# Graph convolution, two graph-attention layers and a feed-forward block with layer norms

A Trainium2 kernel in raw Bass, and a series of changes to it. Each change is traced through the code, then its result is given.

A setup block loads the weights and adjacency, builds masks, transposes and power-of-two scales, and splits the weights into fp16 high and low parts. The main block loops over batches on five engines: a normalised graph convolution first, then attention layer 1 (8 quads of four heads) and layer 2 (2 quads of four row tiles), then a feed-forward block and a last norm. In attention the vector engine fills four `xr` slots and computes row maxima, the scalar engine applies Relu and Exp, gpsimd adds in between, and the tensor engine transposes the result and multiplies it with the values into PSUM. `segment` runs the four engines other than sync through the same skewed quads, with `live` cutting off the ends. Semaphores with running counts order the engines, and some start with a seed equal to the number of free slots.

## The inputs

The reference program's inputs, by name, type and shape:

~~~text
x: float32 [8, 1024, 256]
adj: int32 [1024, 1024]
L0_gnn_W: float32 [256, 512]
L0_gnn_b: float32 [256]
L1_gnn_W_heads: float32 [4, 256, 256]
L1_gnn_a_heads: float32 [4, 512]
L1_gnn_W_out: float32 [1024, 256]
L1_gnn_a_out: float32 [512]
L1_gnn_w1: float32 [256, 256]
L1_gnn_b1: float32 [256]
L1_gnn_w2: float32 [256, 256]
L1_gnn_b2: float32 [256]
L1_gnn_ln_gamma: float32 [256]
L1_gnn_ln_beta: float32 [256]
~~~

## The kernel

This version passes the check below.

~~~python
from contextlib import ExitStack
import concourse.bass as bass
from concourse import mybir
ALU = mybir.AluOpType
ACT = mybir.ActivationFunctionType
F32, F16, BF16, I32 = mybir.dt.float32, mybir.dt.float16, mybir.dt.bfloat16, mybir.dt.int32
AX = mybir.AxisListType.X
P = 128
LN_EPS = 1e-5
ALPHA = 0.01
UNIT = 2.0 ** -7
LIN = ALPHA / UNIT
STEP = (1.0 - ALPHA) / UNIT
RATIO = (1.0 - ALPHA) / ALPHA
MASKED = -(2.0 ** 100)
LN_LOG = 11
W_LOG = 13
LN_SCALE = 2.0 ** LN_LOG
WH_LOG = 15 - 4
VAL_SCALE = 2.0 ** (WH_LOG - LN_LOG - W_LOG)
VALO_SCALE = 2.0 ** (6 - WH_LOG - W_LOG)
X_SLOTS = 4
PAIR = 2
def build(nc, x, adj, w0, b0, w_heads, a_heads, w_out, a_out, w1, b1, w2, b2, gamma, beta, out):
    B, N, F = x.shape
    H = w_heads.shape[0]
    T = N // P
    KF = F // P
    HF = H * F
    KH = HF // P
    V = F + 2
    NF = 2 * H
    assert H == 4 and T == 8 and KF == 2 and HF == N
    QUADS = {1: T, 2: T // 4}
    UB = 4 * (QUADS[1] + QUADS[2])
    QB = QUADS[1] + QUADS[2]
    DMA = 16
    with ExitStack() as ctx:
        def sb(name, shape, dt, stack=ctx):
            return stack.enter_context(nc.sbuf_tensor(name, shape, dt))
        def sem(name):
            return ctx.enter_context(nc.semaphore(name))
        mask_add = sb("mask_add", [P, T * N], BF16)
        adjT = sb("adjT", [P, T, N], F16)
        diag_deg = sb("diag_deg", [P, T, P], F16)
        deg = sb("deg", [P, T], F32)
        w0T = sb("w0T", [P, 2 * KF, F], F32)
        wh_hi = sb("wh_hi", [P, KF, HF + NF], F16)
        wh_lo = sb("wh_lo", [P, KF, HF + NF], F16)
        wo_hi = sb("wo_hi", [P, KH, V], F16)
        wo_lo = sb("wo_lo", [P, KH, V], F16)
        w1_sb = sb("w1_sb", [P, KF, F], F32)
        w2_sb = sb("w2_sb", [P, KF, F], F32)
        b1_col = sb("b1_col", [P, KF], F32)
        b0_bc = sb("b0_bc", [P, F], F32)
        b2_bc = sb("b2_bc", [P, F], F32)
        gamma_bc = sb("gamma_bc", [P, F], F32)
        beta_bc = sb("beta_bc", [P, F], F32)
        ident = sb("ident", [P, P], F32)
        ident16 = sb("ident16", [P, P], F16)
        ones = sb("ones", [P, P], F32)
        half_neg = sb("half_neg", [P, T], F32)
        sc = sb("sc", [P, 16], F32)
        S_WH, S_WO, S_WA, S_WAO, S_F, S_H, S_HINV, S_OINV, S_FO, S_F1, S_F2, S_FO1, S_FO2 = range(13)
        def scale(i):
            return sc[:, i:i + 1]
        psum = [ctx.enter_context(nc.psum_tensor(f"ps{i}", [P, 1024], F32)) for i in range(4)]
        psA, psB, psC, psD = psum
        with ExitStack() as tmp:
            adj_i = sb("adj_i", [P, T, N], I32, tmp)
            adj16 = sb("adj16", [P, T, N], F16, tmp)
            w0_sb = sb("w0_sb", [P, KF, 2 * F], F32, tmp)
            whf = sb("whf", [P, KF, H, F], F32, tmp)
            wof = sb("wof", [P, KH, F], F32, tmp)
            ah_bc = sb("ah_bc", [P, H, 2, F], F32, tmp)
            ao_bc = sb("ao_bc", [P, 2, F], F32, tmp)
            waf = sb("waf", [P, KF, 2, H], F32, tmp)
            wao = sb("wao", [P, KH, 2], F32, tmp)
            sq = sb("sq", [P, KF * HF], F32, tmp)
            sqo = sb("sqo", [P, KH * F], F32, tmp)
            sqa = sb("sqa", [P, 32], F32, tmp)
            nsq = sb("nsq", [P, 4], F32, tmp)
            ei = sb("ei", [P, 4], I32, tmp)
            ki = sb("ki", [P, 4], I32, tmp)
            kf = sb("kf", [P, 4], F32, tmp)
            ksum = sb("ksum", [P, 2], F32, tmp)
            ebits = sb("ebits", [P, 16], F32, tmp)
            eint = sb("eint", [P, 16], I32, tmp)
            adj_in, w_in, a_in, c_in = sem("adj_in"), sem("w_in"), sem("a_in"), sem("c_in")
            zero_done, ident_done = sem("zero_done"), sem("ident_done")
            adj16_done, sq_done, norm_done = sem("adj16_done"), sem("sq_done"), sem("norm_done")
            at_done, at_copied, w0t_done = sem("at_done"), sem("at_copied"), sem("w0t_done")
            setup_dve = sem("setup_dve")
            with nc.Block() as block:
                @block.sync
                def _(sp):
                    sp.dma_start(adj_i[:, 0:T // 2, :], adj[0:N // 2, :].rearrange("(t p) j -> p t j", p=P)).then_inc(adj_in, DMA)
                    sp.dma_start(adj_i[:, T // 2:T, :], adj[N // 2:N, :].rearrange("(t p) j -> p t j", p=P)).then_inc(adj_in, DMA)
                    sp.dma_start(b0_bc[:, :], b0.partition_broadcast(P)).then_inc(c_in, DMA)
                    sp.dma_start(b2_bc[:, :], b2.partition_broadcast(P)).then_inc(c_in, DMA)
                    sp.dma_start(gamma_bc[:, :], gamma.partition_broadcast(P)).then_inc(c_in, DMA)
                    sp.dma_start(beta_bc[:, :], beta.partition_broadcast(P)).then_inc(c_in, DMA)
                    sp.dma_start(b1_col[:, :], b1.rearrange("(k p) -> p k", p=P), allow_slow_non_contiguous=True).then_inc(c_in, DMA)
                    sp.dma_start(w1_sb[:, :, :], w1.rearrange("(k p) n -> p k n", p=P)).then_inc(c_in, DMA)
                    sp.dma_start(w2_sb[:, :, :], w2.rearrange("(k p) n -> p k n", p=P)).then_inc(c_in, DMA)
                    sp.wait_ge(c_in, 7 * DMA)
                @block.scalar
                def _(act):
                    for k in range(KF):
                        act.dma_start(whf[:, k, :, :], w_heads[:, k * P:(k + 1) * P, :].rearrange("h p f -> p h f")).then_inc(w_in, DMA)
                    act.dma_start(wof[:, :, :], w_out.rearrange("(k p) n -> p k n", p=P)).then_inc(w_in, DMA)
                    act.dma_start(w0_sb[:, :, :], w0.rearrange("(k p) n -> p k n", p=P)).then_inc(w_in, DMA)
                    act.dma_start(ah_bc[:, :, :, :].rearrange("p h c f -> p (h c f)"), a_heads.rearrange("h c -> (h c)").partition_broadcast(P)).then_inc(a_in, DMA)
                    act.dma_start(ao_bc[:, :, :].rearrange("p c f -> p (c f)"), a_out.partition_broadcast(P)).then_inc(a_in, DMA)
                    for jt in range(T):
                        act.wait_ge(at_done, jt + 1)
                        nc.scalar.activation(adjT[:, jt, :], psum[jt % 2][:, 0:N // 2].bitcast(F16), ACT.Copy).then_inc(at_copied, 1)
                    act.wait_ge(w0t_done, 1)
                    nc.scalar.activation(w0T[:, :, :].rearrange("p k n -> p (k n)"), psC[:, :], ACT.Copy).then_inc(at_copied, 1)
                @block.gpsimd
                def _(pool):
                    nc.gpsimd.memset(ident[:, :], 0.0).then_inc(zero_done, 1)
                    nc.gpsimd.memset(ident16[:, :], 0.0).then_inc(zero_done, 1)
                    nc.gpsimd.memset(half_neg[:, :], -0.5)
                    nc.gpsimd.memset(ones[:, :], 1.0)
                    pool.wait_ge(zero_done, 2)
                    for m in (ident, ident16):
                        nc.gpsimd.affine_select(out=m[:, :], in_=m[:, :], compare_op=ALU.not_equal, fill=1.0, base=0,
                                                pattern=[[-1, P]], channel_multiplier=1).then_inc(ident_done, 1)
                @block.vector
                def _(dve):
                    chain = [0]
                    def link(instruction):
                        chain[0] += 1
                        instruction.then_inc(setup_dve, 1)
                        dve.wait_ge(setup_dve, chain[0])
                    for half in range(2):
                        t0 = half * T // 2
                        dve.wait_ge(adj_in, 2 * DMA)
                        nc.vector.tensor_copy(adj16[:, t0:t0 + T // 2, :], adj_i[:, t0:t0 + T // 2, :]).then_inc(adj16_done, 1)
                    dve.wait_ge(adj16_done, 2)
                    nc.vector.tensor_scalar(mask_add[:, :], adj16[:, :, :].rearrange("p t j -> p (t j)"), 0.0, MASKED, ALU.is_le, ALU.mult)
                    link(nc.vector.reduce_sum(deg[:, :], adj16[:, :, :], axis=AX))
                    dve.wait_ge(w_in, 4 * DMA)
                    dve.wait_ge(a_in, 2 * DMA)
                    for c in range(2):
                        for k in range(KF):
                            for h in range(H):
                                link(nc.vector.tensor_tensor_reduce(out=sq[:, 0:F], in0=whf[:, k, h, :], in1=ah_bc[:, h, c, :], scale=1.0, scalar=0.0,
                                                                    op0=ALU.mult, op1=ALU.add, accum_out=waf[:, k, c, h:h + 1]))
                        for k in range(KH):
                            link(nc.vector.tensor_tensor_reduce(out=sq[:, 0:F], in0=wof[:, k, :], in1=ao_bc[:, c, :], scale=1.0, scalar=0.0,
                                                                op0=ALU.mult, op1=ALU.add, accum_out=wao[:, k, c:c + 1]))
                    whf_flat = whf[:, :, :, :].rearrange("p k h f -> p (k h f)")
                    wof_flat = wof[:, :, :].rearrange("p k f -> p (k f)")
                    waf_flat = waf[:, :, :, :].rearrange("p k c h -> p (k c h)")
                    wao_flat = wao[:, :, :].rearrange("p k c -> p (k c)")
                    nc.vector.tensor_tensor(sq[:, :], whf_flat, whf_flat, ALU.mult)
                    nc.vector.tensor_tensor(sqo[:, :], wof_flat, wof_flat, ALU.mult)
                    nc.vector.tensor_tensor(sqa[:, 0:16], waf_flat, waf_flat, ALU.mult)
                    nc.vector.tensor_tensor(sqa[:, 16:32], wao_flat, wao_flat, ALU.mult).then_inc(sq_done, 1)
                    dve.wait_ge(ident_done, 2)
                    for t in range(T):
                        last = nc.vector.tensor_scalar(diag_deg[:, t, :], ident16[:, :], deg[:, t:t + 1], None, ALU.mult)
                    dve.wait_ge(norm_done, 1)
                    nc.vector.reduce_max(nsq[:, 0:1], psA[:, :], axis=AX)
                    nc.vector.reduce_max(nsq[:, 1:2], psB[:, 0:F], axis=AX)
                    nc.vector.reduce_max(nsq[:, 2:3], psD[:, 0:NF], axis=AX)
                    link(nc.vector.reduce_max(nsq[:, 3:4], psD[:, NF:NF + 2], axis=AX))
                    link(nc.vector.tensor_scalar(ei[:, :], nsq[:, :].bitcast(I32), 23, None, ALU.logical_shift_right))
                    link(nc.vector.tensor_scalar(ei[:, :], ei[:, :], 129.0, None, ALU.add))
                    link(nc.vector.tensor_scalar(ki[:, :], ei[:, :], 1, None, ALU.logical_shift_right))
                    link(nc.vector.tensor_copy(kf[:, :], ki[:, :]))
                    nc.vector.tensor_tensor(ksum[:, 0:1], kf[:, 0:1], kf[:, 1:2], ALU.add)
                    link(nc.vector.tensor_tensor(ksum[:, 1:2], kf[:, 0:1], kf[:, 3:4], ALU.add))
                    link(nc.vector.memset(ebits[:, :], 127.0))
                    nc.vector.tensor_scalar(ebits[:, 0:4], kf[:, 0:4], -1.0, 254.0 + W_LOG, ALU.mult, ALU.add)
                    nc.vector.tensor_scalar(ebits[:, S_F:S_F + 1], kf[:, 2:3], -float(LN_LOG + W_LOG), None, ALU.add)
                    nc.vector.tensor_scalar(ebits[:, S_H:S_H + 1], kf[:, 0:1], -1.0, 254.0 + WH_LOG, ALU.mult, ALU.add)
                    nc.vector.tensor_scalar(ebits[:, S_HINV:S_HINV + 1], kf[:, 0:1], -float(WH_LOG), None, ALU.add)
                    nc.vector.tensor_scalar(ebits[:, S_OINV:S_OINV + 1], ksum[:, 0:1], -127.0 - 6.0, None, ALU.add)
                    link(nc.vector.tensor_scalar(ebits[:, S_FO:S_FO + 1], ksum[:, 1:2], -127.0 - float(WH_LOG + W_LOG), None, ALU.add))
                    link(nc.vector.tensor_scalar(eint[:, :], ebits[:, :], 1.0, 254.0, ALU.max, ALU.min))
                    link(nc.vector.tensor_scalar(sc[:, :].bitcast(I32), eint[:, :], 23, None, ALU.logical_shift_left))
                    nc.vector.tensor_scalar(scale(S_F1), scale(S_F), STEP, None, ALU.mult)
                    nc.vector.tensor_scalar(scale(S_F2), scale(S_F), LIN, None, ALU.mult)
                    nc.vector.tensor_scalar(scale(S_FO1), scale(S_FO), STEP, None, ALU.mult)
                    nc.vector.tensor_scalar(scale(S_FO2), scale(S_FO), LIN, None, ALU.mult)
                    for src, hi, lo, s in (
                        (whf[:, :, :, :].rearrange("p k h f -> p k (h f)"), wh_hi[:, :, 0:HF], wh_lo[:, :, 0:HF], S_WH),
                        (waf[:, :, :, :].rearrange("p k c h -> p k (c h)"), wh_hi[:, :, HF:HF + NF], wh_lo[:, :, HF:HF + NF], S_WA),
                        (wof[:, :, :], wo_hi[:, :, 0:F], wo_lo[:, :, 0:F], S_WO),
                        (wao[:, :, :], wo_hi[:, :, F:V], wo_lo[:, :, F:V], S_WAO),
                    ):
                        link(nc.vector.tensor_scalar(hi, src, scale(s), None, ALU.mult))
                        link(nc.vector.scalar_tensor_tensor(lo, src, scale(s), hi, ALU.mult, ALU.subtract))
                @block.tensor
                def _(pe):
                    pe.wait_ge(ident_done, 2)
                    pe.wait_ge(w_in, 4 * DMA)
                    for k in range(2 * KF):
                        for o in range(KF):
                            last = nc.tensor.transpose(psC[:, k * F + o * P:k * F + (o + 1) * P], w0_sb[:, o, k * P:(k + 1) * P], ident[:, :])
                    last.then_inc(w0t_done, 1)
                    pe.wait_ge(adj16_done, 2)
                    for jt in range(T):
                        if jt >= 2:
                            pe.wait_ge(at_copied, jt - 1)
                        for it in range(T):
                            last = nc.tensor.transpose(psum[jt % 2][:, it * P // 2:(it + 1) * P // 2].bitcast(F16),
                                                       adj16[:, it, jt * P:(jt + 1) * P], ident16[:, :])
                        last.then_inc(at_done, 1)
                    pe.wait_ge(at_copied, T)
                    pe.wait_ge(sq_done, 1)
                    for c in range(2):
                        for k in range(KF):
                            nc.tensor.matmul(psA[:, c * 512:(c + 1) * 512], ones[:, :], sq[:, k * HF + c * 512:k * HF + (c + 1) * 512],
                                             start=k == 0, stop=k == KF - 1)
                    for k in range(KH):
                        nc.tensor.matmul(psB[:, 0:F], ones[:, :], sqo[:, k * F:(k + 1) * F], start=k == 0, stop=k == KH - 1)
                    for k in range(KF):
                        nc.tensor.matmul(psD[:, 0:NF], ones[:, :], sqa[:, k * NF:(k + 1) * NF], start=k == 0, stop=k == KF - 1)
                    for k in range(KH):
                        last = nc.tensor.matmul(psD[:, NF:NF + 2], ones[:, :], sqa[:, 16 + 2 * k:18 + 2 * k], start=k == 0, stop=k == KH - 1)
                    last.then_inc(norm_done, 1)
        xx = sb("xx", [P, T, F], F32)
        yy = sb("yy", [P, T, F], F32)
        hs_hi = sb("hs_hi", [P, 2048], F16)
        hs_lo = sb("hs_lo", [P, 2048], F16)
        cat = sb("cat", [P, 4, N], F32)
        val_hi = sb("val_hi", [P, T, H, V], F16)
        val_lo = sb("val_lo", [P, T, H, V], F16)
        valo_hi = sb("valo_hi", [P, T * V], F16)
        valo_lo = sb("valo_lo", [P, T * V], F16)
        f2o = sb("f2o", [P, N], F32)
        f1h = sb("f1h", [P, T * H], F32)
        f1o = sb("f1o", [P, T], F32)
        f2c = sb("f2c", [P, H], F32)
        f2oc = sb("f2oc", [P, 1], F32)
        shift = sb("shift", [P, (T + 2) * 4], F32)
        mx = sb("mx", [P, 4], F32)
        zt = sb("zt", [P, 2, 4], F32)
        rden = sb("rden", [P, 4], F32)
        stats = sb("stats", [P, T, 6], F32)
        mv = sb("mv", [P, T, 2], F32)
        rstd = sb("rstd", [P, T], F32)
        mask_row = sb("mask_row", [P, N], BF16)
        xr = sb("xr", [P, X_SLOTS, N], F32)
        rr = sb("rr", [P, PAIR, N], F32)
        pr = sb("pr", [P, PAIR, N], F32)
        pt_hi = sb("pt_hi", [P, PAIR, N], F16)
        pt_lo = sb("pt_lo", [P, PAIR, N], F16)
        yq = sb("yq", [P, 4 * F], F32)
        eq = sb("eq", [P, 4 * F], F32)
        ht_hi = sb("ht_hi", [P, KH * P], F16)
        ht_lo = sb("ht_lo", [P, KH * P], F16)
        diag = sb("diag", [P, H, P], F32)
        h0_hi = hs_hi[:, :].rearrange("p (t f) -> p t f", t=T)
        h0_lo = hs_lo[:, :].rearrange("p (t f) -> p t f", t=T)
        h1_hi = hs_hi[:, :].rearrange("p (k n) -> p k n", k=KF)
        h1_lo = hs_lo[:, :].rearrange("p (k n) -> p k n", k=KF)
        o2T, ffT = cat[:, 0:2, :], cat[:, 2:4, :]
        x_in, out_done = sem("x_in"), sem("out_done")
        ones_done = sem("ones_done")
        stats_done, mv_done, rstd_done, yn_done = sem("stats_done"), sem("mv_done"), sem("rstd_done"), sem("yn_done")
        eps_done, pow_done = sem("eps_done"), sem("pow_done")
        h0hi_done, h0_done = sem("h0hi_done"), sem("h0_done")
        z_ps, cat_act, cat_dve = sem("z_ps"), sem("cat_act"), sem("cat_dve")
        x1_ps, x1_done, h1_ps = sem("x1_ps"), sem("x1_done"), sem("h1_ps")
        h1hi_done, h1_done = sem("h1hi_done"), sem("h1_done")
        wh_ps, whhi_done, wh_done = sem("wh_ps"), sem("whhi_done"), sem("wh_done")
        f2c_done, diag_done, bc_ps, f2_ready = sem("f2c_done"), sem("diag_done"), sem("bc_ps"), sem("f2_ready")
        row_done, x_done, zt_done, bias_done = sem("row_done"), sem("x_done"), sem("zt_done"), sem("bias_done")
        r_done, z_done, p_done = sem("r_done"), sem("z_done"), sem("p_done")
        pt_ps, hi_done, lo_done, mm_done = sem("pt_ps"), sem("hi_done"), sem("lo_done"), sem("mm_done")
        rden_done, y_done, exp_done = sem("rden_done"), sem("y_done"), sem("exp_done")
        em1_done, elu_done = sem("em1_done"), sem("elu_done")
        ht_ps, hthi_done, ht_done = sem("ht_ps"), sem("hthi_done"), sem("ht_done")
        proj_ps, valohi_done = sem("proj_ps"), sem("valohi_done")
        o2t_ps, o2t_act, o2t_dve = sem("o2t_ps"), sem("o2t_act"), sem("o2t_dve")
        ff1_ps, ff1_done, ff2_ps = sem("ff1_ps"), sem("ff1_done"), sem("ff2_ps")
        b2_done, beta_done, ffn_done, gam_done, fin_done = sem("b2_done"), sem("beta_done"), sem("ffn_done"), sem("gam_done"), sem("fin_done")
        def segment(eng, b, layer, quad):
            g0 = b * QB + (0 if layer == 1 else QUADS[1])
            nq = QUADS[layer]
            lo, hi = 2, nq - 2
            for q in range(-2, min(lo, nq + 2)):
                quad(g0 + q, q, False)
            if hi > lo:
                with eng.Fori(lo, hi) as l:
                    quad(g0 + l, l, True)
            for q in range(max(lo, hi), nq + 2):
                quad(g0 + q, q, False)
        def live(layer, l, full, d, u=0):
            return full or 0 <= 4 * l + u + d < 4 * QUADS[layer]
        def cols(l, width, size, offset=0):
            return bass.ds(l * width + offset, size)
        held = {e: sem(f"held_{e}") for e in ("pool", "dve")}
        def hold(eng, name, s, value):
            eng.wait_ge(s, value)
            eng.sem_inc(held[name], 1)
        block = ctx.enter_context(nc.Block())
        @block.sync
        def _(sp):
            with sp.Fori(0, B) as b:
                sp.wait_ge(fin_done, b)
                sp.dma_start(xx[:, :, :], x[bass.ds(b, 1), :, :].rearrange("b (t p) f -> p (b t) f", p=P)).then_inc(x_in, DMA)
                sp.wait_ge(fin_done, b + 1)
                sp.dma_start(out[bass.ds(b, 1), :, :].rearrange("b (t p) f -> p (b t) f", p=P), yy[:, :, :]).then_inc(out_done, DMA)
            sp.wait_ge(out_done, B * DMA)
        @block.gpsimd
        def _(pool):
            nc.gpsimd.memset(val_hi[:, :, :, F:V], 1.0)
            nc.gpsimd.memset(valo_hi[:, :].rearrange("p (t v) -> p t v", t=T)[:, :, F:V], 1.0).then_inc(ones_done, 1)
            pool.sem_inc(z_done, X_SLOTS)
            def rsqrt(count):
                hold(pool, "pool", mv_done, count)
                nc.gpsimd.tensor_scalar(rstd[:, :], mv[:, :, 1], LN_EPS, None, ALU.add).then_inc(eps_done, 1)
                pool.wait_ge(eps_done, count)
                nc.gpsimd.tensor_tensor(rstd[:, :], rstd[:, :], half_neg[:, :], ALU.pow).then_inc(pow_done, 1)
            with pool.Fori(0, B) as b:
                rsqrt(b * 3 + 1)
                hold(pool, "pool", pow_done, b * 3 + 1)
                nc.gpsimd.tensor_scalar(rstd[:, :], rstd[:, :], LN_SCALE, None, ALU.mult).then_inc(rstd_done, 1)
                rsqrt(b * 3 + 2)
                hold(pool, "pool", pow_done, b * 3 + 2)
                nc.gpsimd.tensor_scalar(rstd[:, :], rstd[:, :], LN_SCALE, None, ALU.mult).then_inc(rstd_done, 1)
                for jt in range(T):
                    pool.wait_ge(f2c_done, b * 2 * T + jt + 1)
                    if jt:
                        pool.wait_ge(bc_ps, b * 2 * T + jt)
                    nc.gpsimd.tensor_tensor(diag[:, :, :], ident[:, :].unsqueeze(1).to_broadcast([P, H, P]),
                                            f2c[:, :].unsqueeze(2).to_broadcast([P, H, P]), ALU.mult).then_inc(diag_done, 1)
                nc.gpsimd.tensor_copy(mask_row[:, :], mask_add[:, 0:N]).then_inc(row_done, 1)
                for layer in (1, 2):
                    def quad(g, l, full, layer=layer):
                        n = g * 4
                        for u in range(4):
                            if live(layer, l, full, 2, u):
                                pool.wait_ge(r_done, n + u + 3)
                                nc.gpsimd.tensor_tensor(rr[:, u % PAIR, :], rr[:, u % PAIR, :], xr[:, (u + 2) % X_SLOTS, :],
                                                        ALU.add).then_inc(z_done, 1)
                            if u == 2 and layer == 1 and live(layer, l, full, 8) and live(layer, l, full, 7):
                                hold(pool, "pool", x_done, n + 8)
                                nc.gpsimd.tensor_copy(mask_row[:, :], mask_add[:, cols(l + 2, N, N)]).then_inc(row_done, 1)
                    segment(pool, b, layer, quad)
                pool.wait_ge(o2t_ps, b * 2 + 2)
                nc.gpsimd.tensor_tensor(yy[:, :, :], yy[:, :, :], b2_bc[:, :].unsqueeze(1).to_broadcast([P, T, F]), ALU.add).then_inc(b2_done, 1)
                nc.gpsimd.tensor_tensor(xx[:, :, :], xx[:, :, :], beta_bc[:, :].unsqueeze(1).to_broadcast([P, T, F]), ALU.add).then_inc(beta_done, 1)
                rsqrt(b * 3 + 3)
        @block.scalar
        def _(act):
            act.sem_inc(p_done, PAIR)
            act.wait_ge(ones_done, 1)
            with act.Fori(0, B) as b:
                act.wait_ge(yn_done, b * 3 + 1)
                nc.scalar.activation(hs_hi[:, :], yy[:, :, :].rearrange("p t f -> p (t f)"), ACT.Relu).then_inc(h0hi_done, 1)
                for k in range(KF):
                    act.wait_ge(z_ps, b * 4 + 2 * k + 1)
                    nc.scalar.activation(cat[:, KF + k, :], psum[2 * k][:, :], ACT.Copy, scale=1.0 / LN_SCALE).then_inc(cat_act, 1)
                for k in range(KF):
                    act.wait_ge(h1_ps, b * 2 + k + 1)
                    nc.scalar.activation(h1_hi[:, k, :], psum[2 + k][:, :], ACT.Relu).then_inc(h1hi_done, 1)
                for jt in range(T + 1):
                    if jt < T:
                        act.wait_ge(wh_ps, b * T + jt + 1)
                        nc.scalar.activation(val_hi[:, jt, :, 0:F], psum[jt % 2][:, :].rearrange("p (h f) -> p h f", h=H),
                                             ACT.Copy, scale=VAL_SCALE).then_inc(whhi_done, 1)
                    if jt >= 1:
                        act.wait_ge(bc_ps, b * 2 * T + jt)
                        nc.scalar.activation(cat[:, :, (jt - 1) * P:jt * P], psum[2 + (jt - 1) % 2][:, 512:1024].rearrange("p (h n) -> p h n", h=H),
                                             ACT.Copy).then_inc(f2_ready, 1)
                for layer in (1, 2):
                    def quad(g, l, full, layer=layer):
                        n = g * 4
                        s0 = 0 if layer == 1 else 4 * T
                        def rectify(u):
                            if live(layer, l, full, 2, u):
                                m, dq = (u + 2) % 4, (u + 2) // 4
                                if m == 0:
                                    act.wait_ge(bias_done, g + 2)
                                f1 = f1h if layer == 1 else f1o
                                act.wait_ge(p_done, n + u + 1 + PAIR)
                                nc.scalar.activation(rr[:, m % PAIR, :], xr[:, m, :], ACT.Relu, bias=f1[:, cols(l + dq, 4, 1, m)],
                                                     scale=RATIO).then_inc(r_done, 1)
                        post = layer == 1 and live(layer, l, full, -8)
                        if post:
                            act.wait_ge(ht_ps, b * T + l - 1)
                            act.wait_ge(proj_ps, b * T + l - 2)
                            nc.scalar.activation(ht_hi[:, :], psD[:, :], ACT.Copy, scale=scale(S_H)).then_inc(hthi_done, 1)
                        for u in range(4):
                            if u != 2:
                                rectify(u)
                            if live(layer, l, full, 0, u):
                                act.wait_ge(pt_ps, n + u + 1)
                                act.wait_ge(mm_done, n + u + 1)
                                nc.scalar.activation(pt_hi[:, u % PAIR, :], psum[u % PAIR][:, :], ACT.Copy).then_inc(hi_done, 1)
                            if live(layer, l, full, 1, u):
                                m, dq = (u + 1) % 4, (u + 1) // 4
                                act.wait_ge(z_done, n + u + 2 + X_SLOTS)
                                nc.scalar.activation(pr[:, m % PAIR, :], rr[:, m % PAIR, :], ACT.Exp, bias=shift[:, cols(l + dq, 4, 1, s0 + m)],
                                                     scale=UNIT).then_inc(p_done, 1)
                            if u == 2:
                                rectify(u)
                            if u == 1 and live(layer, l, full, -4):
                                act.wait_ge(y_done, n + PAIR)
                                if layer == 1:
                                    act.wait_ge(ht_ps, b * T + l - 1)
                                nc.scalar.activation(eq[:, :], yq[:, :], ACT.Exp).then_inc(exp_done, 1)
                            if u == 1 and post:
                                act.wait_ge(proj_ps, b * T + l - 1)
                                nc.scalar.activation(valo_hi[:, cols(l - 2, V, F)], psD[:, 0:F], ACT.Copy, scale=VALO_SCALE).then_inc(valohi_done, 1)
                            if u == 2 and post:
                                act.wait_ge(bc_ps, b * 2 * T + T + l - 1)
                                nc.scalar.activation(f2o[:, cols(l - 2, P, P)], psD[:, 512:512 + P], ACT.Copy).then_inc(f2_ready, 1)
                    segment(act, b, layer, quad)
                act.wait_ge(o2t_ps, b * 2 + 1)
                nc.scalar.activation(o2T[:, 0, :], psA[:, :], ACT.Copy).then_inc(o2t_act, 1)
                for k in range(KF):
                    act.wait_ge(ff1_ps, b * 2 + k + 1)
                    nc.scalar.activation(ffT[:, k, :], psum[2 + k][:, :], ACT.Relu, bias=b1_col[:, k:k + 1]).then_inc(ff1_done, 1)
        @block.vector
        def _(dve):
            def layernorm(b, i, src):
                for t in range(T):
                    last = nc.vector.bn_stats(stats[:, t, :], src[:, t, :])
                last.then_inc(stats_done, 1)
                hold(dve, "dve", stats_done, b * 3 + i)
                for t in range(T):
                    last = nc.vector.bn_aggr(mv[:, t, :], stats[:, t, :])
                last.then_inc(mv_done, 1)
                dve.wait_ge(mv_done, b * 3 + i)
                if i < 3:
                    dve.wait_ge(rstd_done, b * 2 + i)
                else:
                    dve.wait_ge(pow_done, b * 3 + i)
                for t in range(T):
                    last = nc.vector.tensor_scalar(yy[:, t, :], src[:, t, :], mv[:, t, 0:1], rstd[:, t:t + 1], ALU.subtract, ALU.mult)
                last.then_inc(yn_done, 1)
            dve.sem_inc(lo_done, PAIR)
            dve.sem_inc(y_done, PAIR)
            with dve.Fori(0, B) as b:
                dve.wait_ge(x_in, b * DMA + DMA)
                dve.wait_ge(out_done, b * DMA)
                layernorm(b, 1, xx)
                dve.wait_ge(yn_done, b * 3 + 1)
                dve.wait_ge(h0hi_done, b + 1)
                nc.vector.scalar_tensor_tensor(hs_lo[:, :], yy[:, :, :].rearrange("p t f -> p (t f)"), 0.0, hs_hi[:, :],
                                               ALU.max, ALU.subtract).then_inc(h0_done, 1)
                for t in range(T):
                    last = nc.vector.scalar_tensor_tensor(xx[:, t, :], b0_bc[:, :], deg[:, t:t + 1], xx[:, t, :], ALU.mult, ALU.add)
                last.then_inc(x1_done, 1)
                for k in range(KF):
                    dve.wait_ge(z_ps, b * 4 + 2 * k + 2)
                    nc.vector.tensor_scalar(cat[:, k, :], psum[2 * k + 1][:, :], 1.0 / LN_SCALE, None, ALU.mult).then_inc(cat_dve, 1)
                dve.wait_ge(x1_done, b * 3 + 1)
                for i in range(2):
                    dve.wait_ge(x1_ps, b * 2 + i + 1)
                    half = xx[:, i * T // 2:(i + 1) * T // 2, :]
                    nc.vector.tensor_tensor(half, psum[i][:, :].rearrange("p (t f) -> p t f", f=F), half, ALU.add).then_inc(x1_done, 1)
                dve.wait_ge(x1_done, b * 3 + 3)
                layernorm(b, 2, xx)
                for k in range(KF):
                    dve.wait_ge(h1hi_done, b * 2 + k + 1)
                    nc.vector.scalar_tensor_tensor(h1_lo[:, k, :], psum[2 + k][:, :], 0.0, h1_hi[:, k, :], ALU.max, ALU.subtract).then_inc(h1_done, 1)
                for jt in range(T):
                    side = psum[2 + jt % 2]
                    dve.wait_ge(wh_ps, b * T + jt + 1)
                    if jt:
                        dve.wait_ge(diag_done, b * 2 * T + jt)
                    nc.vector.tensor_scalar(f1h[:, jt * H:(jt + 1) * H], side[:, 0:H], scale(S_F1), None, ALU.mult)
                    nc.vector.tensor_scalar(f2c[:, :], side[:, H:NF], scale(S_F2), None, ALU.mult).then_inc(f2c_done, 1)
                    dve.wait_ge(whhi_done, b * T + jt + 1)
                    nc.vector.scalar_tensor_tensor(val_lo[:, jt, :, 0:F], psum[jt % 2][:, :].rearrange("p (h f) -> p h f", h=H), VAL_SCALE,
                                                   val_hi[:, jt, :, 0:F], ALU.mult, ALU.subtract).then_inc(wh_done, 1)
                for layer in (1, 2):
                    def quad(g, l, full, layer=layer):
                        n = g * 4
                        s0 = 0 if layer == 1 else 4 * T
                        def masked_row(u):
                            if not live(layer, l, full, 5, u):
                                return
                            m, dq = (u + 5) % 4, (u + 5) // 4
                            hold(dve, "dve", bias_done, g + dq)
                            hold(dve, "dve", z_done, n + u + 6)
                            if layer == 1:
                                if m == 0:
                                    if not full and l == -2:
                                        hold(dve, "dve", f2_ready, b * 2 * T + T)
                                    hold(dve, "dve", row_done, b * T + l + 3)
                                row, f2 = mask_row[:, :], cat[:, m, :]
                            else:
                                if m == 0 and l == -2:
                                    hold(dve, "dve", f2_ready, b * 2 * T + 2 * T)
                                tile = 4 * (l + dq) + m
                                row, f2 = mask_add[:, tile * N:(tile + 1) * N], f2o[:, :]
                            nc.vector.tensor_tensor_reduce(out=xr[:, m, :], in0=f2, in1=row, scale=1.0, scalar=MASKED * 2,
                                                           op0=ALU.add, op1=ALU.max, accum_out=mx[:, m:m + 1]).then_inc(x_done, 1)
                        def maxima():
                            f1 = (f1h if layer == 1 else f1o)[:, cols(l + 1, 4, 4)]
                            dve.wait_ge(x_done, n + 8)
                            nc.vector.scalar_tensor_tensor(zt[:, 0, :], mx[:, :], RATIO, f1, ALU.mult, ALU.add).then_inc(zt_done, 1)
                            dve.wait_ge(zt_done, g * 2 + 3)
                            nc.vector.scalar_tensor_tensor(zt[:, 1, :], zt[:, 0, :], 0.0, mx[:, :], ALU.max, ALU.add).then_inc(zt_done, 1)
                            dve.wait_ge(zt_done, g * 2 + 4)
                            nc.vector.tensor_scalar(shift[:, cols(l + 1, 4, 4, s0)], zt[:, 1, :], -UNIT, None, ALU.mult).then_inc(bias_done, 1)
                        post = layer == 1 and live(layer, l, full, -8)
                        if post:
                            dve.wait_ge(hthi_done, b * T + l - 1)
                            nc.vector.scalar_tensor_tensor(ht_lo[:, :], psD[:, :], scale(S_H), ht_hi[:, :], ALU.mult, ALU.subtract).then_inc(ht_done, 1)
                        for u in range(4):
                            if u == 2:
                                masked_row(u)
                                if live(layer, l, full, 4):
                                    maxima()
                            if live(layer, l, full, -1, u):
                                k = (u - 1) % PAIR
                                dve.wait_ge(hi_done, n + u)
                                nc.vector.tensor_tensor(pt_lo[:, k, :], psum[k][:, :], pt_hi[:, k, :], ALU.subtract).then_inc(lo_done, 1)
                            if u != 2:
                                masked_row(u)
                            if u == 2 and live(layer, l, full, -4):
                                dve.wait_ge(exp_done, g)
                                nc.vector.tensor_scalar(eq[:, :], eq[:, :], 1.0, -1.0, ALU.min, ALU.add).then_inc(em1_done, 1)
                                dve.wait_ge(em1_done, g)
                                to = eq[:, :] if layer == 1 else yy[:, 4 * (l - 1):4 * l, :].rearrange("p t f -> p (t f)")
                                nc.vector.scalar_tensor_tensor(to, yq[:, :], 0.0, eq[:, :], ALU.max, ALU.add).then_inc(elu_done, 1)
                            if live(layer, l, full, -2, u):
                                k = (u - 2) % 4
                                o = psC[:, (k % PAIR) * 512:(k % PAIR) * 512 + F + 1]
                                dve.wait_ge(mm_done, n + u - 1 + PAIR)
                                nc.vector.reciprocal(rden[:, k:k + 1], o[:, F:F + 1]).then_inc(rden_done, 1)
                                dve.wait_ge(rden_done, n + u - 1)
                                nc.vector.tensor_scalar(yq[:, k * F:(k + 1) * F], o[:, 0:F], rden[:, k:k + 1], scale(S_HINV if layer == 1 else S_OINV),
                                                        ALU.mult, ALU.mult).then_inc(y_done, 1)
                            if u == 1 and post:
                                dve.wait_ge(valohi_done, b * T + l - 1)
                                nc.vector.scalar_tensor_tensor(valo_lo[:, cols(l - 2, V, F)], psD[:, 0:F], VALO_SCALE, valo_hi[:, cols(l - 2, V, F)],
                                                               ALU.mult, ALU.subtract)
                                nc.vector.tensor_scalar(f1o[:, cols(l - 2, 1, 1)], psD[:, F:F + 1], scale(S_FO1), None, ALU.mult)
                                nc.vector.tensor_scalar(f2oc[:, :], psD[:, F + 1:F + 2], scale(S_FO2), None, ALU.mult).then_inc(f2c_done, 1)
                                dve.wait_ge(f2c_done, b * 2 * T + T + l - 1)
                                nc.vector.tensor_scalar(diag[:, 0, :], ident[:, :], f2oc[:, :], None, ALU.mult).then_inc(diag_done, 1)
                    segment(dve, b, layer, quad)
                dve.wait_ge(o2t_ps, b * 2 + 2)
                nc.vector.tensor_copy(o2T[:, 1, :], psB[:, :]).then_inc(o2t_dve, 1)
                dve.wait_ge(b2_done, b + 1)
                for i in range(2):
                    dve.wait_ge(ff2_ps, b * 2 + i + 1)
                    half = yy[:, i * T // 2:(i + 1) * T // 2, :]
                    nc.vector.tensor_tensor(half, psum[i][:, :].rearrange("p (t f) -> p t f", f=F), half, ALU.add).then_inc(ffn_done, 1)
                dve.wait_ge(ffn_done, b * 2 + 2)
                layernorm(b, 3, yy)
                dve.wait_ge(yn_done, b * 3 + 3)
                nc.vector.tensor_tensor(yy[:, :, :], yy[:, :, :], gamma_bc[:, :].unsqueeze(1).to_broadcast([P, T, F]), ALU.mult).then_inc(gam_done, 1)
                dve.wait_ge(gam_done, b + 1)
                dve.wait_ge(beta_done, b + 1)
                nc.vector.tensor_tensor(yy[:, :, :], yy[:, :, :], xx[:, :, :], ALU.add).then_inc(fin_done, 1)
        @block.tensor
        def _(pe):
            def product(to, wide, pairs, start_to=None):
                for i, (lhsT, rhs) in enumerate(pairs):
                    last = nc.tensor.matmul(to, lhsT, rhs, start=i == 0, stop=i == len(pairs) - 1)
                return last
            pe.sem_inc(mm_done, PAIR)
            with pe.Fori(0, B) as b:
                pe.wait_ge(h0hi_done, b + 1)
                pe.wait_ge(h0_done, b + 1)
                for k in range(KF):
                    fk = slice(k * P, (k + 1) * P)
                    for c in range(2):
                        last = product(psum[2 * k][:, c * 512:(c + 1) * 512], 512,
                                       [(h[:, jt, fk], adjT[:, jt, c * 512:(c + 1) * 512]) for jt in range(T) for h in (h0_hi, h0_lo)])
                    last.then_inc(z_ps, 1)
                    for t in range(T):
                        last = product(psum[2 * k + 1][:, t * P:(t + 1) * P], P, [(h[:, t, fk], diag_deg[:, t, :]) for h in (h0_hi, h0_lo)])
                    last.then_inc(z_ps, 1)
                pe.wait_ge(cat_act, b * 2 + 2)
                pe.wait_ge(cat_dve, b * 2 + 2)
                for i in range(2):
                    for t in range(T // 2):
                        tok = slice((i * 4 + t) * P, (i * 4 + t + 1) * P)
                        last = product(psum[i][:, t * F:(t + 1) * F], F, [(cat[:, k, tok], w0T[:, k, :]) for k in range(4)])
                    last.then_inc(x1_ps, 1)
                pe.wait_ge(yn_done, b * 3 + 2)
                for k in range(KF):
                    for t in range(T):
                        last = nc.tensor.transpose(psum[2 + k][:, t * P:(t + 1) * P], yy[:, t, k * P:(k + 1) * P], ident[:, :])
                    last.then_inc(h1_ps, 1)
                pe.wait_ge(h1_done, b * 2 + 2)
                for jt in range(T + 1):
                    if jt < T:
                        tok = slice(jt * P, (jt + 1) * P)
                        if jt >= 2:
                            pe.wait_ge(wh_done, b * T + jt - 1)
                            pe.wait_ge(f2_ready, b * 2 * T + jt - 1)
                        three = [(h1_hi, wh_hi), (h1_hi, wh_lo), (h1_lo, wh_hi)]
                        for c in range(2):
                            product(psum[jt % 2][:, c * 512:(c + 1) * 512], 512,
                                    [(h[:, k, tok], w[:, k, c * 512:(c + 1) * 512]) for k in range(KF) for h, w in three])
                        product(psum[2 + jt % 2][:, 0:NF], NF, [(h[:, k, tok], w[:, k, HF:HF + NF]) for k in range(KF) for h, w in three]).then_inc(wh_ps, 1)
                    if jt >= 1:
                        pe.wait_ge(diag_done, b * 2 * T + jt)
                        nc.tensor.matmul(psum[2 + (jt - 1) % 2][:, 512:1024], ones[:, :], diag[:, :, :].rearrange("p h n -> p (h n)"),
                                         start=True, stop=True).then_inc(bc_ps, 1)
                for layer in (1, 2):
                    def quad(g, l, full, layer=layer):
                        n = g * 4
                        for u in range(4):
                            if u == 2 and layer == 1 and live(layer, l, full, -8):
                                pe.wait_ge(diag_done, b * 2 * T + T + l - 1)
                                nc.tensor.matmul(psD[:, 512:512 + P], ones[:, :], diag[:, 0, :], start=True, stop=True).then_inc(bc_ps, 1)
                            if live(layer, l, full, 0, u):
                                pe.wait_ge(p_done, n + u + 1 + PAIR)
                                pe.wait_ge(lo_done, n + u + 1)
                                for t in range(T):
                                    last = nc.tensor.transpose(psum[u % PAIR][:, t * P:(t + 1) * P], pr[:, u % PAIR, t * P:(t + 1) * P], ident[:, :])
                                last.then_inc(pt_ps, 1)
                            if live(layer, l, full, -1, u):
                                m = (u - 1) % 4
                                o = psC[:, (m % PAIR) * 512:(m % PAIR) * 512 + 512]
                                hi, lo = pt_hi[:, m % PAIR, :], pt_lo[:, m % PAIR, :]
                                pe.wait_ge(y_done, n + u)
                                pe.wait_ge(hi_done, n + u)
                                for t in range(T):
                                    vh = val_hi[:, t, m, 0:F + 1] if layer == 1 else valo_hi[:, t * V:t * V + F + 1]
                                    vl = val_lo[:, t, m, 0:F] if layer == 1 else valo_lo[:, t * V:t * V + F]
                                    nc.tensor.matmul(o[:, 0:F + 1], hi[:, t * P:(t + 1) * P], vh, start=t == 0, stop=False)
                                    nc.tensor.matmul(o[:, 0:F], hi[:, t * P:(t + 1) * P], vl, start=False, stop=False)
                                pe.wait_ge(lo_done, n + u + PAIR)
                                for t in range(T):
                                    vh = val_hi[:, t, m, 0:F + 1] if layer == 1 else valo_hi[:, t * V:t * V + F + 1]
                                    last = nc.tensor.matmul(o[:, 0:F + 1], lo[:, t * P:(t + 1) * P], vh, start=False, stop=t == T - 1)
                                last.then_inc(mm_done, 1)
                            if u == 0 and layer == 1 and live(layer, l, full, -8):
                                pe.wait_ge(ht_done, b * T + l - 1)
                                product(psD[:, 0:V], V, [(h[:, k * P:(k + 1) * P], w[:, k, :]) for k in range(KH)
                                                         for h, w in ((ht_hi, wo_hi), (ht_hi, wo_lo), (ht_lo, wo_hi))]).then_inc(proj_ps, 1)
                            if u == 3 and layer == 1 and live(layer, l, full, -4):
                                pe.wait_ge(elu_done, g)
                                pe.wait_ge(f2_ready, b * 2 * T + T + l - 1)
                                for k in range(KH):
                                    last = nc.tensor.transpose(psD[:, k * P:(k + 1) * P], eq[:, k * P:(k + 1) * P], ident[:, :])
                                last.then_inc(ht_ps, 1)
                    segment(pe, b, layer, quad)
                pe.wait_ge(elu_done, b * QB + QB)
                for k in range(KF):
                    for t in range(T):
                        last = nc.tensor.transpose(psum[k][:, t * P:(t + 1) * P], yy[:, t, k * P:(k + 1) * P], ident[:, :])
                    last.then_inc(o2t_ps, 1)
                pe.wait_ge(o2t_act, b + 1)
                pe.wait_ge(o2t_dve, b + 1)
                for m in range(KF):
                    for c in range(2):
                        last = product(psum[2 + m][:, c * 512:(c + 1) * 512], 512,
                                       [(w1_sb[:, k, m * P:(m + 1) * P], o2T[:, k, c * 512:(c + 1) * 512]) for k in range(KF)])
                    last.then_inc(ff1_ps, 1)
                pe.wait_ge(ff1_done, b * 2 + 2)
                for i in range(2):
                    for t in range(T // 2):
                        tok = slice((i * 4 + t) * P, (i * 4 + t + 1) * P)
                        last = product(psum[i][:, t * F:(t + 1) * F], F, [(ffT[:, k, tok], w2_sb[:, k, :]) for k in range(KF)])
                    last.then_inc(ff2_ps, 1)
_INS = ['x', 'adj', 'L0_gnn_W', 'L0_gnn_b', 'L1_gnn_W_heads', 'L1_gnn_a_heads', 'L1_gnn_W_out', 'L1_gnn_a_out',
        'L1_gnn_w1', 'L1_gnn_b1', 'L1_gnn_w2', 'L1_gnn_b2', 'L1_gnn_ln_gamma', 'L1_gnn_ln_beta']
def kernel(**inputs):
    import numpy as np
    import concourse.bacc as bacc
    from concourse.bass_utils import run_bass_kernel_spmd
    nc = bacc.Bacc("TRN2", target_bir_lowering=False, num_devices=1)
    arrays, args = {}, []
    for name in _INS:
        a = np.ascontiguousarray(inputs[name])
        arrays[f"in_{name}"] = a
        args.append(nc.dram_tensor(f"in_{name}", a.shape, mybir.dt.from_np(a.dtype), kind="ExternalInput").ap())
    out = nc.dram_tensor("out", arrays["in_x"].shape, F32, kind="ExternalOutput").ap()
    build(nc, *args, out)
    r = run_bass_kernel_spmd(nc, [arrays], core_ids=[0])
    return r.results[0]["out"]
~~~

## The check

Each version is built for the chip and then run in the instruction-level simulator with its race detector on. The run must end, and the outputs must be finite and agree with the reference within bounds. A version can fail by a data race (a PSUM bank conflict among them), a semaphore race, a deadlock, NaN or inf, wrong values, a read of memory that it has not written, or a refusal by the build. The simulator fills memory that was never written with NaN and refuses most reads of bytes that still belong to an earlier tile.

## Change 1, to the kernel above

~~~diff
--- before.py
+++ after.py
@@ -425,7 +425,7 @@
                 for t in range(T):
                     last = nc.vector.bn_stats(stats[:, t, :], src[:, t, :])
                 last.then_inc(stats_done, 1)
-                hold(dve, "dve", stats_done, b * 3 + i)
+                dve.wait_ge(stats_done, b * 3 + i)
                 for t in range(T):
                     last = nc.vector.bn_aggr(mv[:, t, :], stats[:, t, :])
                 last.then_inc(mv_done, 1)
@@ -481,8 +481,7 @@
                             if not live(layer, l, full, 5, u):
                                 return
                             m, dq = (u + 5) % 4, (u + 5) // 4
-                            hold(dve, "dve", bias_done, g + dq)
-                            hold(dve, "dve", z_done, n + u + 6)
+                            dve.wait_ge(z_done, n + u + 6)
                             if layer == 1:
                                 if m == 0:
                                     if not full and l == -2:
~~~

The change turns the `stats_done` and `z_done` holds on the vector engine into plain waits and removes the `bias_done` hold from `masked_row`. Two things are to be checked: whether the reads of `mx` and `zt` in `maxima` end before later instructions overwrite those buffers, and whether the wait on `z_done` proves that slot `xr[:, m, :]` is free when `masked_row` writes it.

`maxima` reads `mx` in its two `zt` instructions. Each adds one to `zt_done`, so `dve.wait_ge(zt_done, g * 2 + 4)` returns only when both have completed. Their reads of `mx` and `zt[:, 0, :]` have then ended before `masked_row(3)` writes `mx` column 0. The `shift` instruction reads `zt[:, 1, :]` and raises `bias_done` to g + 2. The scalar engine's `rectify` of row 4g + 4 waits for that count, gpsimd's add of that row waits for its `r_done`, and `masked_row(3)` waits for `z_done` at n + 9, which is four seeds and the adds of rows 0 to 4g + 4. So this read too has ended before the next `maxima`.

`masked_row` writes row n + u + 5 into slot (u + 5) % 4, last used by row n + u + 1. With the `X_SLOTS` seed of 4, `z_done` at n + u + 6 means n + u + 2 adds, ending with that row. The add reads the slot after the Relu's `r_done`, so both readers have finished. `stats_done` keeps its value and its place before `bn_aggr`.

Verdict: it passes the check.

Result: the version passed the check.

## Change 2, to the kernel above

~~~diff
--- before.py
+++ after.py
@@ -302,12 +302,14 @@
         block = ctx.enter_context(nc.Block())
         @block.sync
         def _(sp):
+            sp.sem_inc(fin_done, 1)
+            sp.sem_inc(out_done, DMA)
             with sp.Fori(0, B) as b:
-                sp.wait_ge(fin_done, b)
+                sp.wait_ge(fin_done, b + 1)
                 sp.dma_start(xx[:, :, :], x[bass.ds(b, 1), :, :].rearrange("b (t p) f -> p (b t) f", p=P)).then_inc(x_in, DMA)
-                sp.wait_ge(fin_done, b + 1)
+                sp.wait_ge(fin_done, b + 2)
                 sp.dma_start(out[bass.ds(b, 1), :, :].rearrange("b (t p) f -> p (b t) f", p=P), yy[:, :, :]).then_inc(out_done, DMA)
-            sp.wait_ge(out_done, B * DMA)
+            sp.wait_ge(out_done, (B + 1) * DMA)
         @block.gpsimd
         def _(pool):
             nc.gpsimd.memset(val_hi[:, :, :, F:V], 1.0)
~~~

The change has the sync engine add one to `fin_done` and `DMA` to `out_done` before its loop, and raises its own waits by the same amounts. Two things are to be checked: whether the vector engine's wait on `out_done` keeps `layernorm` from writing `yy` before the previous store has read it, and whether each `fin_done` wait still stands for the intended batch's final addition.

At batch b the vector engine waits for `b * DMA` on `out_done`, and the seed already holds 16, so this count covers only the stores up to batch b - 2. The line before it waits for `b * DMA + DMA` on `x_in`. Sync issues store b - 1 and then load b on one queue. Both have 128 as slowest dimension on each side, so both run on all 16 engines. The DMA page of the Trainium skill states that each engine's semaphore increment is a strongly ordered write, landing after that engine's earlier writes. All 16 increments of load b therefore follow the end of store b - 1, and `layernorm` writes `yy` after that.

`fin_done` holds the seed of 1 plus one increment per final addition. The load waits for b + 1, which is the addition of batch b - 1, and the store waits for b + 2, the addition of batch b. The closing wait for `(B + 1) * DMA` is the seed plus all B stores.

Verdict: it passes the check.

Result: the version passed the check.

## Change 3, on top of change 2

~~~diff
--- before.py
+++ after.py
@@ -380,15 +380,15 @@
                             if live(layer, l, full, 2, u):
                                 m, dq = (u + 2) % 4, (u + 2) // 4
                                 if m == 0:
-                                    act.wait_ge(bias_done, g + 2)
+                                    act.wait_ge(bias_done, g + 3)
                                 f1 = f1h if layer == 1 else f1o
                                 act.wait_ge(p_done, n + u + 1 + PAIR)
                                 nc.scalar.activation(rr[:, m % PAIR, :], xr[:, m, :], ACT.Relu, bias=f1[:, cols(l + dq, 4, 1, m)],
                                                      scale=RATIO).then_inc(r_done, 1)
                         post = layer == 1 and live(layer, l, full, -8)
                         if post:
-                            act.wait_ge(ht_ps, b * T + l - 1)
-                            act.wait_ge(proj_ps, b * T + l - 2)
+                            act.wait_ge(ht_ps, b * T + l)
+                            act.wait_ge(proj_ps, b * T + l - 1)
                             nc.scalar.activation(ht_hi[:, :], psD[:, :], ACT.Copy, scale=scale(S_H)).then_inc(hthi_done, 1)
                         for u in range(4):
                             if u != 2:
@@ -407,10 +407,10 @@
                             if u == 1 and live(layer, l, full, -4):
                                 act.wait_ge(y_done, n + PAIR)
                                 if layer == 1:
-                                    act.wait_ge(ht_ps, b * T + l - 1)
+                                    act.wait_ge(ht_ps, b * T + l)
                                 nc.scalar.activation(eq[:, :], yq[:, :], ACT.Exp).then_inc(exp_done, 1)
                             if u == 1 and post:
-                                act.wait_ge(proj_ps, b * T + l - 1)
+                                act.wait_ge(proj_ps, b * T + l)
                                 nc.scalar.activation(valo_hi[:, cols(l - 2, V, F)], psD[:, 0:F], ACT.Copy, scale=VALO_SCALE).then_inc(valohi_done, 1)
                             if u == 2 and post:
                                 act.wait_ge(bc_ps, b * 2 * T + T + l - 1)
@@ -441,9 +441,10 @@
                 last.then_inc(yn_done, 1)
             dve.sem_inc(lo_done, PAIR)
             dve.sem_inc(y_done, PAIR)
+            dve.sem_inc(bias_done, 1)
             with dve.Fori(0, B) as b:
                 dve.wait_ge(x_in, b * DMA + DMA)
-                dve.wait_ge(out_done, b * DMA)
+                dve.wait_ge(out_done, b * DMA + DMA)
                 layernorm(b, 1, xx)
                 dve.wait_ge(yn_done, b * 3 + 1)
                 dve.wait_ge(h0hi_done, b + 1)
@@ -483,7 +484,7 @@
                             if not live(layer, l, full, 5, u):
                                 return
                             m, dq = (u + 5) % 4, (u + 5) // 4
-                            hold(dve, "dve", bias_done, g + dq)
+                            hold(dve, "dve", bias_done, g + dq + 1)
                             hold(dve, "dve", z_done, n + u + 6)
                             if layer == 1:
                                 if m == 0:
@@ -565,6 +566,8 @@
                     last = nc.tensor.matmul(to, lhsT, rhs, start=i == 0, stop=i == len(pairs) - 1)
                 return last
             pe.sem_inc(mm_done, PAIR)
+            pe.sem_inc(ht_ps, 1)
+            pe.sem_inc(proj_ps, 1)
             with pe.Fori(0, B) as b:
                 pe.wait_ge(h0hi_done, b + 1)
                 pe.wait_ge(h0_done, b + 1)
~~~

The change gives `bias_done`, `ht_ps` and `proj_ps` a starting count of one and raises their waits, and the vector engine's `out_done` wait, to match. Two things are to be checked: whether every wait on `bias_done`, `ht_ps` and `proj_ps` stands for the same event as before, and whether the `out_done` wait proves that exactly the earlier batches' stores of `yy` have finished.

With its seed, `bias_done` stands at g + 3 after the `maxima` of quad g. `rectify` waits for g + 3, and `masked_row` waits for g + dq + 1, one above its earlier value, so each names the same `maxima`. The transposes of `eq` run for l = 1 to 8, so `ht_ps` reaches b * T + l + 1 after quad l. Both scalar waits for b * T + l thus mean the transposes of quad l - 1, before `ht_hi` is copied and before `eq` is overwritten. The projections run for l = 2 to 9, so `proj_ps` reaches b * T + l in quad l. The `valo_hi` wait for b * T + l is that projection, and the wait for b * T + l - 1 ahead of `ht_hi` is the one before it.

`out_done` starts at 16 and each store adds 16. At batch b the vector engine waits for 16b + 16, which is the seed and the b stores of batches 0 to b - 1. Store b is issued only after `fin_done` of batch b, so it cannot fill the count early.

Verdict: it passes the check.

Result: the version passed the check.

## Change 4, on top of change 3

~~~diff
--- before.py
+++ after.py
@@ -380,7 +380,7 @@
                             if live(layer, l, full, 2, u):
                                 m, dq = (u + 2) % 4, (u + 2) // 4
                                 if m == 0:
-                                    act.wait_ge(bias_done, g + 3)
+                                    act.wait_ge(bias_done, g + 2)
                                 f1 = f1h if layer == 1 else f1o
                                 act.wait_ge(p_done, n + u + 1 + PAIR)
                                 nc.scalar.activation(rr[:, m % PAIR, :], xr[:, m, :], ACT.Relu, bias=f1[:, cols(l + dq, 4, 1, m)],
~~~

The change lowers the scalar engine's `bias_done` wait in `rectify` from `g + 3` to `g + 2`. Two things are to be checked: whether that wait proves that `masked_row` has filled the `xr` slots of the quad before `ACT.Relu` reads them, and whether the `shift` columns of that quad are written by `maxima` before `ACT.Exp` takes them as bias.

In the version it starts from, `bias_done` begins at 1 and stands at g + 3 after the `maxima` of quad g. Take batch 0, layer 1, l = -1, so g = -1 and n = -4. The first live `rectify` is u = 2, with m = 0. Its wait is now for g + 2 = 1, which the seed satisfies, and its `p_done` wait is for 1 against a seed of 2. The vector engine's first `masked_row` waits for `f2_ready` at 8, which the scalar engine's last `cat` copy raises just before it enters the quads. With both waits already met, the scalar engine reads `xr[:, 0, :]` with nothing ordering it after that write. `xr` is allocated after `tmp` closes, so the slot still holds bytes of the setup's tensors, not written as `xr`.

`shift` for this quad is written by the same `maxima`, which the lowered wait no longer covers, and the `z_done` wait before `ACT.Exp` leads back to that Relu and not to the `maxima`. That is a second fault. The Exp of row 0 comes at u = 3, after the Relu at u = 2, so the read of `xr` is met first.

Verdict: it reads memory that it has not written, or goes out of bounds.

Result: the version read memory that it had not written, or went out of bounds.

~~~text
RuntimeError: Attempt to read data for sbuf tensor xr (id: 68) accessed memory that's potentially conflicting with
  - sqo (line 40, 
~~~
